# A change to a kernel

A Trainium2 kernel in Tile. Each change is traced through the code before it is run; then its result is given, and at the end why.

## The inputs

From the reference program:

~~~python
kernel_name = 'mk_metaformer_d2_conv_nchw128_e9d46f'
~~~

The reference program's inputs, by name, type and shape:

~~~text
x: float32 [4, 128, 64, 64]
L0_conv_Wq: float32 [128, 128]
L0_conv_bq: float32 [128]
L0_conv_Wk: float32 [128, 128]
L0_conv_bk: float32 [128]
L0_conv_Wv: float32 [128, 128]
L0_conv_bv: float32 [128]
L0_conv_Wo: float32 [128, 128]
L0_conv_bo: float32 [128]
L0_conv_off_dw_w: float32 [32, 1, 7, 7]
L0_conv_off_dw_b: float32 [32]
L0_conv_ln_w: float32 [32]
L0_conv_ln_b: float32 [32]
L0_conv_off_pw_w: float32 [2, 32]
L0_conv_rpe_w: float32 [128, 1, 3, 3]
L0_conv_rpe_b: float32 [128]
L0_ffn_W: float32 [128, 128]
L0_ffn_V: float32 [128, 128]
L0_ffn_gamma: float32 [128]
L0_ffn_beta: float32 [128]
L1_conv_W_in: float32 [8, 128, 512]
L1_conv_conv_w: float32 [8, 256, 4]
L1_conv_conv_b: float32 [8, 256]
L1_conv_W_xproj: float32 [8, 256, 40]
L1_conv_W_dt: float32 [8, 8, 256]
L1_conv_b_dt: float32 [8, 256]
L1_conv_A_log: float32 [8, 256, 16]
L1_conv_D_skip: float32 [8, 256]
L1_conv_W_out: float32 [8, 256, 128]
L1_conv_rms_w: float32 [8, 128]
L1_ffn_gate_w: float32 [64, 128]
L1_ffn_gate_b: float32 [64]
L1_ffn_weight1: float32 [64, 129, 512]
L1_ffn_weight2: float32 [64, 513, 128]
~~~

## The kernel

This version passes the check below. Parts that the changes do not touch are left out, as marked.

~~~python
from contextlib import ExitStack
import concourse.bass as bass
import concourse.tile as tile
from concourse import mybir
from concourse._compat import with_exitstack
from concourse.masks import make_identity
F32 = mybir.dt.float32
AF = mybir.ActivationFunctionType
ALU = mybir.AluOpType
AX = mybir.AxisListType
EXP_LN = "natural_log_exp_and_others"
PSUM = bass.MemoryType.PSUM
DRAM = bass.MemoryType.DRAM
P = 128
B = 4
H = W = 64
L = H * W
G = 4
HD = P // G
K = 7
BLK = 512
ROWS = BLK // W
NBLK = L // BLK
TC = 16
KR, KC = ROWS + K - 1, TC + K - 1
NKEY = KR * KC
CH_ROWS = (5, 5, 4)
CHK = CH_ROWS[0] * KC
NPAD = len(CH_ROWS) * CHK
DEPTH = 8
NH = 2
DI = NH * P
NS = 16
RK = 8
DC = 4
TL = 512
NCK = L // TL
E = 64
HID = 512
NHC = HID // P
RT = 128
V_BQ, V_BK, V_BV, V_BO, V_DWB, V_LNW, V_LNB, V_RPEB, V_GAMMA, V_BETA, V_GATEB, V_N = range(12)
class Ops:
    def __init__(self, nc, const):
        self.nc = nc
        self.ident = const.tile([P, P], F32, name="ident")
        make_identity(nc, self.ident)
        self.avg = const.tile([P, P], F32, name="avg")
        nc.vector.memset(self.avg, 1.0 / P)
        self.one = const.tile([P, 1], F32, name="one")
        nc.vector.memset(self.one, 1.0)
        self.eps5 = const.tile([P, 1], F32, name="eps5")
        nc.vector.memset(self.eps5, 1e-5)
        self.eps6 = const.tile([P, 1], F32, name="eps6")
        nc.vector.memset(self.eps6, 1e-6)
    def rstd(self, out, var, eps):
        self.nc.scalar.activation(out, var, AF.Ln, bias=eps)
        self.nc.scalar.activation(out, out, AF.Exp, scale=-0.5)
    def norm(self, out, x, n, avg, eps, work, psum, tag="mm"):
        nc = self.nc
        mean = psum.tile([P, n], F32, tag=tag, name="mean")
        nc.tensor.matmul(mean, avg, x, start=True, stop=True)
        xm = work.tile([P, n], F32, tag="xm", name="xm")
        nc.vector.tensor_tensor(xm, x, mean, ALU.subtract)
        sq = work.tile([P, n], F32, tag="sq", name="sq")
        nc.gpsimd.tensor_tensor(sq, xm, xm, ALU.mult)
        var = psum.tile([P, n], F32, tag=tag, name="var")
        nc.tensor.matmul(var, avg, sq, start=True, stop=True)
        r = work.tile([P, n], F32, tag="rstd", name="rstd")
# ... lines 70 to 75 left out
def rows(ap, a=ROWS):
    return ap.rearrange("p (a b) -> p a b", a=a)
def conv_layer(tc, ops, I, x1_d, wx_d, stats):
    nc = tc.nc
    with ExitStack() as ctx:
        c = ctx.enter_context(tc.tile_pool(name="l0c", bufs=1))
        big = ctx.enter_context(tc.tile_pool(name="l0big", bufs=1))
        w = ctx.enter_context(tc.tile_pool(name="l0w", bufs=2))
        ps = ctx.enter_context(tc.tile_pool(name="l0ps", bufs=3, space=PSUM))
        ps_l = ctx.enter_context(tc.tile_pool(name="l0psl", bufs=2, space=PSUM))
        ps_t = ctx.enter_context(tc.tile_pool(name="l0pst", bufs=2, space=PSUM))
        ps_a = ctx.enter_context(tc.tile_pool(name="l0psa", bufs=1, space=PSUM))
        vec = c.tile([P, V_N], F32, name="vec")
        nc.sync.dma_start(out=vec, in_=I["vec"])
        proj = c.tile([P, 5, P], F32, name="proj")
        nc.sync.dma_start(out=proj, in_=I["proj"])
        wq, wk, wv, wo, wf = (proj[:, i, :] for i in range(5))
        dww = c.tile([P, K * K], F32, name="dww")
        nc.sync.dma_start(out=dww, in_=I["dw"])
        rpe = c.tile([P, 9], F32, name="rpe")
        nc.sync.dma_start(out=rpe, in_=I["rpe"])
        offw = c.tile([P, 2, P], F32, name="offw")
        nc.sync.dma_start(out=offw, in_=I["offw"])
        mask = c.tile([P, 9, NKEY], F32, name="mask")
        nc.sync.dma_start(out=mask, in_=I["mask"])
        def col(i):
            return vec[:, i : i + 1]
        gavg = c.tile([P, P], F32, name="gavg")
# ... lines 104 to 106 left out
        rwo = c.tile([P, 9, P], F32, name="rwo")
        for t in range(9):
            nc.vector.tensor_scalar(rwo[:, t, :], wo, rpe[:, t : t + 1], None, ALU.mult)
        exps = [c.tile([P, NPAD], F32, name=f"exps{i}") for i in range(6)]
# ... lines 111 to 113 left out
        scale = HD**-0.5
        for b in range(B):
            xn = big.tile([P, H + 1, W + 1], F32, tag="xn", name="xn")
            nc.gpsimd.memset(xn[:, H, :], 0.0)
            nc.gpsimd.memset(xn[:, 0:H, W : W + 1], 0.0)
            qp = big.tile([P, H + 6, W + 6], F32, tag="qp", name="qp", bufs=2)
# ... lines 120 to 123 left out
            qt = big.tile([P, NBLK, W // TC, ROWS * TC], F32, tag="qt", name="qt")
            kt = big.tile([P, H, W], F32, tag="kt", name="kt")
            vt = big.tile([P, H, W], F32, tag="vt", name="vt")
            for i in range(NBLK):
                r = i * ROWS
                xb = w.tile([P, BLK], F32, tag="xb", name="xb")
                nc.sync.dma_start(out=xb, in_=I["x"][:, b, i * BLK : (i + 1) * BLK])
                ops.norm(xn[:, r : r + ROWS, 0:W], xb, BLK, ops.avg, ops.eps6, w, ps)
                pq = ps.tile([P, BLK], F32, tag="mm", name="pq")
# ... lines 133 to 143 left out
            for i in range(NBLK):
                r = i * ROWS
                acc = w.tile([P, BLK], F32, tag="acc", name="acc")
# ... lines 147 to 159 left out
                on = w.tile([P, BLK], F32, tag="on", name="on")
# ... lines 161 to 163 left out
                for ax in range(2):
                    po = ps.tile([P, BLK], F32, tag="mm", name="po")
                    nc.tensor.matmul(po, offw[:, ax, :], on, start=True, stop=True)
                    f = w.tile([P, BLK], F32, tag=f"frac{ax}", name="f")
# ... lines 168 to 172 left out
                for dy, eng in ((0, nc.gpsimd), (1, nc.vector)):
                    left = xn[:, r + dy : r + dy + ROWS, 0:W]
                    right = xn[:, r + dy : r + dy + ROWS, 1 : W + 1]
                    t = w.tile([P, BLK], F32, tag=f"lerp{dy}", name="t")
# ... lines 177 to 184 left out
                for wt, bias, to in ((wk, V_BK, kt), (wv, V_BV, vt)):
                    pk = ps.tile([P, BLK], F32, tag="mm", name="pk")
# ... lines 187 to 190 left out
            for i in range(NBLK):
                r = i * ROWS
                r0 = min(max(r - 3, 0), H - KR)
                sblk = w.tile([P, ROWS, W], F32, tag="sblk", name="sblk")
                for j in range(W // TC):
# ... lines 196 to 198 left out
                    vw = w.tile([P, KR, KC], F32, tag="vw", name="vw")
                    nc.gpsimd.tensor_copy(vw, vt[:, r0 : r0 + KR, c0 : c0 + KC])
                    vw = vw.rearrange("p a b -> p (a b)")
                    pv = ps_t.tile([P, 3, P], F32, tag="tr", name="pv")
                    vk = w.tile([P, 3, P], F32, tag="vk", name="vk")
# ... lines 204 to 211 left out
                    top = w.tile([P, G], F32, tag="top", name="top", bufs=3)
                    tot = w.tile([P, G], F32, tag="tot", name="tot", bufs=3)
                    pa = ps_a.tile([P, P], F32, tag="pa", name="pa")
                    for g in range(G):
                        ch = slice(g * HD, (g + 1) * HD)
                        pl = ps_l.tile([P, NKEY], F32, tag="pl", name="pl")
# ... lines 218 to 224 left out
                        lg = w.tile([P, NKEY], F32, tag="lg", name="lg")
# ... lines 226 to 242 left out
                        pt = ps_t.tile([P, 3, P], F32, tag="tr", name="pt")
# ... lines 244 to 247 left out
                        at = w.tile([P, 3, P], F32, tag="at", name="at")
# ... lines 249 to 258 left out
                    att = w.tile([P, P], F32, tag="att", name="att")
# ... lines 260 to 265 left out
                    pt = ps_t.tile([P, 3, P], F32, tag="tr", name="pt")
# ... lines 267 to 274 left out
                po = ps.tile([P, BLK], F32, tag="mm", name="po")
# ... lines 276 to 288 left out
                xr = w.tile([P, BLK], F32, tag="xb", name="xr")
                nc.sync.dma_start(out=xr, in_=I["x"][here])
                x1 = w.tile([P, BLK], F32, tag="x1", name="x1")
                nc.vector.scalar_tensor_tensor(x1, po, col(V_BO), xr, ALU.add, ALU.add)
                nc.sync.dma_start(out=x1_d[here], in_=x1)
                tn = w.tile([P, BLK], F32, tag="on", name="tn")
                ops.norm(tn, x1, BLK, ops.avg, ops.eps5, w, ps)
                pw = ps.tile([P, BLK], F32, tag="mm", name="pw")
                nc.tensor.matmul(pw, wf, tn, start=True, stop=True)
                wx = w.tile([P, BLK], F32, tag="wx", name="wx")
# ... lines 299 to 301 left out
def recurrence(tc, ops, I, stats, wx_d, x1_d, x2_d):
    nc = tc.nc
    with ExitStack() as ctx:
        c = ctx.enter_context(tc.tile_pool(name="rc", bufs=1))
        w = ctx.enter_context(tc.tile_pool(name="rw", bufs=3))
        ps = ctx.enter_context(tc.tile_pool(name="rps", bufs=2, space=PSUM))
        vt = c.tile([P, P], F32, name="vt")
        nc.sync.dma_start(out=vt, in_=I["V"])
        vec = c.tile([P, V_N], F32, name="vec")
        nc.sync.dma_start(out=vec, in_=I["vec"])
        mv = c.tile([P, 2], F32, name="mv")
        nc.vector.bn_aggr(mv, stats.rearrange("p n s -> p (n s)"))
        sc = c.tile([P, 1], F32, name="sc")
        ops.rstd(sc, mv[:, 1:2], ops.eps5)
        nc.vector.tensor_tensor(sc, sc, vec[:, V_GAMMA : V_GAMMA + 1], ALU.mult)
        sh = c.tile([P, 1], F32, name="sh")
        nc.vector.tensor_tensor(sh, mv[:, 0:1], sc, ALU.mult)
        nc.vector.tensor_tensor(sh, vec[:, V_BETA : V_BETA + 1], sh, ALU.subtract)
        y0 = c.tile([P, B], F32, name="y0")
        nc.vector.memset(y0, 0.0)
        before = y0
        for n in range(L // RT):
            here = (slice(None), slice(None), slice(n * RT, (n + 1) * RT))
            wx = w.tile([P, B, RT], F32, tag="wx", name="wx")
            nc.sync.dma_start(out=wx, in_=wx_d[here])
            x1 = w.tile([P, B, RT], F32, tag="x1", name="x1")
            nc.sync.dma_start(out=x1, in_=x1_d[here])
            nc.vector.tensor_scalar(wx, wx, sc, sh, ALU.mult, ALU.add)
            p = ps.tile([P, RT, B], F32, tag="p", name="p")
            nc.tensor.matmul(
                p, ops.ident, wx.rearrange("p b t -> p t b"), start=True, stop=False,
                skip_group_check=True,
            )
            y = w.tile([P, RT, B], F32, tag="y", name="y")
            for t in range(RT):
                nc.tensor.matmul(
                    p[:, t, :], vt, before, start=False, stop=True, skip_group_check=True
                )
                nc.scalar.activation(y[:, t, :], p[:, t, :], AF.Sigmoid)
                before = y[:, t, :]
            nc.gpsimd.tensor_tensor(x1, x1, y.rearrange("p t b -> p b t"), ALU.add)
            nc.sync.dma_start(out=x2_d[here], in_=x1)
W_MADE = NH * P
W_I, W_Z, W_X, W_DT = 0, DI, 2 * DI, 2 * DI + NH * P
W_OUT, W_GIVEN = 3 * DI + NH * P, 3 * DI + 2 * NH * P
def mamba_weights(tc, ops, I, made_d):
    nc = tc.nc
    with tc.tile_pool(name="mw", bufs=2) as w:
        skip = w.tile([P, DEPTH, NH], F32, name="skip", bufs=1)
        nc.sync.dma_start(out=skip, in_=I["m_skip"])
        for l in range(DEPTH):
            made = w.tile([P, W_MADE], F32, tag="made", name="made")
            for h in range(NH):
                nc.vector.tensor_scalar(
                    made[:, h * P : (h + 1) * P], ops.ident, skip[:, l, h : h + 1], None, ALU.mult
                )
            nc.sync.dma_start(out=made_d[l], in_=made)
class Body:
    def __init__(self, ck, l, b):
        self.ck, self.l, self.b = ck, l, b
        self.Cb = {}
def mamba(tc, ops, I, made_d, x2_d, x3_d):
    nc = tc.nc
    NSLOT = NS // 2 * NH
    NB = TL // P
    HQ = TL // 2
    with ExitStack() as ctx:
        c = ctx.enter_context(tc.tile_pool(name="mc", bufs=1))
        wp = ctx.enter_context(tc.tile_pool(name="mwp", bufs=2))
        w1 = ctx.enter_context(tc.tile_pool(name="mw1", bufs=1))
        w = ctx.enter_context(tc.tile_pool(name="mwk", bufs=2))
        dap = ctx.enter_context(tc.tile_pool(name="mda", bufs=4))
        hsp = ctx.enter_context(tc.tile_pool(name="mhs", bufs=5))
        cbp = ctx.enter_context(tc.tile_pool(name="mcb", bufs=8))
        up = ctx.enter_context(tc.tile_pool(name="mu", bufs=6))
        dr = ctx.enter_context(tc.tile_pool(name="mdr", bufs=4, space=DRAM))
        psf = ctx.enter_context(tc.tile_pool(name="mpf", bufs=2, space=PSUM))
        psx = ctx.enter_context(tc.tile_pool(name="mpx", bufs=2, space=PSUM))
        psy = ctx.enter_context(tc.tile_pool(name="mpy", bufs=1, space=PSUM))
        cb = c.tile([P, DEPTH, NH], F32, name="cb")
        nc.sync.dma_start(out=cb, in_=I["m_cb"])
        bdt = c.tile([P, DEPTH, NH], F32, name="bdt")
        nc.sync.dma_start(out=bdt, in_=I["m_bdt"])
        rmsw = c.tile([P, DEPTH], F32, name="rmsw")
        nc.sync.dma_start(out=rmsw, in_=I["m_rms"])
        A = c.tile([P, DEPTH, NH, NS], F32, name="A")
# ... lines 388 to 390 left out
        i64 = c.tile([P, 64], F32, name="i64")
        nc.vector.tensor_tensor(i64, ops.ident[:, 0:64], ops.ident[:, 64:P], ALU.add)
        taps = c.tile([P, DEPTH, NH, DC], F32, name="taps")
        nc.sync.dma_start(out=taps, in_=I["m_taps"])
        tail = c.tile([P, DEPTH, B, NH, DC - 1], F32, name="tail")
        nc.vector.memset(tail, 0.0)
        state = c.tile([P, DEPTH, B, NH, NS], F32, name="state")
        nc.vector.memset(state, 0.0)
        us = {}
        weights = {}
        def bank():
            return psf.tile([P, TL], F32, tag="f", name="f")
        def blocks(ap):
            return ap.rearrange("p (q b t) -> p b q t", q=2, b=NB)
        def load(l):
            made = wp.tile([P, W_MADE], F32, tag="made", name="made")
            nc.sync.dma_start(out=made, in_=made_d[l])
            given = wp.tile([P, W_GIVEN], F32, tag="given", name="given")
            nc.sync.dma_start(out=given, in_=I["m_given"][l])
            weights[l] = made, given
        def start_a(o):
            o.x2 = w1.tile([P, TL], F32, tag="x2", name="x2")
            nc.sync.dma_start(out=o.x2, in_=x2_d[:, o.b, o.ck * TL : (o.ck + 1) * TL])
        def start_b(o):
            mean = bank()
            nc.tensor.matmul(mean, ops.avg, o.x2, start=True, stop=True)
            o.xm = w1.tile([P, TL], F32, tag="xm", name="xm")
            nc.vector.tensor_tensor(o.xm, o.x2, mean, ALU.subtract)
        def start_c(o):
            sq = w1.tile([P, TL], F32, tag="sq", name="sq")
            nc.scalar.activation(sq, o.xm, AF.Square)
            o.var = bank()
            nc.tensor.matmul(o.var, ops.avg, sq, start=True, stop=True)
            rstd(o.var, ops.eps6)
        def start_d(o):
            us[o.b] = up.tile([P, TL], F32, tag="u", name="u")
            nc.vector.tensor_tensor(us[o.b], o.xm, o.var, ALU.mult)
        def rstd(v, eps):
            r = w1.tile([P, TL], F32, tag="r", name="r")
            nc.scalar.activation(r, v, AF.Ln, bias=eps)
            nc.scalar.activation(v, r, AF.Exp, scale=-0.5)
        def proj(o, h):
            if h == 0:
                o.made, o.given = weights[o.l]
                o.u = us[o.b]
                o.xc = w.tile([P, NH, TL], F32, tag="xc", name="xc")
                o.v = {}
            v = o.v[h] = bank()
            at = W_I + h * P
            nc.tensor.matmul(v, o.given[:, at : at + P], o.u, start=True, stop=True)
            nc.scalar.activation(
                o.xc[:, h, :], v, AF.Copy, scale=taps[:, o.l, h, DC - 1 : DC]
            )
        def tap(o, h, k):
            x, tl = o.xc[:, h, :], tail[:, o.l, o.b, h, :]
            t = taps[:, o.l, h, DC - 1 - k : DC - k]
            nc.vector.scalar_tensor_tensor(
                x[:, k:], o.v[h][:, : TL - k], t, x[:, k:], ALU.mult, ALU.add
            )
            nc.vector.scalar_tensor_tensor(
                x[:, :k], tl[:, DC - 1 - k :], t, x[:, :k], ALU.mult, ALU.add
            )
            if k == DC - 1:
                nc.vector.tensor_copy(tl, o.v[h][:, TL - k :])
        def silu(o):
            o.gate = w.tile([P, NH, TL], F32, tag="gate", name="gate")
            for h in range(NH):
                x = o.xc[:, h, :]
                nc.scalar.activation(x, x, AF.Silu, bias=cb[:, o.l, h : h + 1])
            for h in range(NH):
                pz = bank()
                at = W_Z + h * P
                nc.tensor.matmul(pz, o.given[:, at : at + P], o.u, start=True, stop=True)
                nc.scalar.activation(o.gate[:, h, :], pz, AF.Silu)
            nc.scalar.preload_act_table_set(EXP_LN)
        def xproj(o):
            pd = bank()
            for h in range(NH):
                at = W_X + h * P
                nc.tensor.matmul(
                    pd, o.given[:, at : at + P], o.xc[:, h, :], start=h == 0, stop=h == NH - 1
                )
            o.dbl = w1.tile([P, NB, 2, 64], F32, tag="dbl", name="dbl")
            nc.scalar.copy(o.dbl, blocks(pd))
            o.c_d = dr.tile([NS, TL], F32, tag="c_d", name="c_d")
            for q in range(2):
                nc.sync.dma_start(
                    out=o.c_d[:, q * HQ : (q + 1) * HQ].rearrange("s (n t) -> s n t", n=NB),
                    in_=o.dbl[RK + NS : RK + 2 * NS, :, q, :],
                )
        def give_c(o, sp):
            o.Cb[sp] = cbp.tile([P, 2, TL], F32, tag="Cb", name="Cb")
            nc.sync.dma_start(
                out=o.Cb[sp], in_=o.c_d[2 * sp : 2 * sp + 2].partition_broadcast(P)
            )
        def step_proj(o):
            o.pt = {}
            for h in range(NH):
                o.pt[h] = bank()
                at = W_DT + h * P
                nc.tensor.matmul(
                    blocks(o.pt[h]), o.given[:, at : at + P], o.dbl, start=True, stop=True
                )
        def softplus(o):
            o.dt = w.tile([P, NH, TL], F32, tag="dt", name="dt")
            e = w1.tile([P, NH, TL], F32, tag="yTs", name="e")
            lg = w1.tile([P, NH, TL], F32, tag="dtx", name="lg")
            for h in range(NH):
                nc.scalar.activation(e[:, h, :], o.pt[h], AF.Abs, bias=bdt[:, o.l, h : h + 1])
                nc.vector.tensor_scalar(
                    o.dt[:, h, :], o.pt[h], bdt[:, o.l, h : h + 1], 0.0, ALU.add, ALU.max
                )
            nc.scalar.activation(e, e, AF.Exp, scale=-1.0)
            nc.scalar.activation(lg, e, AF.Ln, bias=ops.one)
            nc.gpsimd.tensor_tensor(o.dt, o.dt, lg, ALU.add)
            nc.vector.tensor_scalar(lg, e, 1.0, 1.0, ALU.add, ALU.subtract)
            nc.gpsimd.tensor_tensor(e, e, lg, ALU.subtract)
            nc.gpsimd.tensor_tensor(o.dt, o.dt, e, ALU.add)
        def step_x(o):
            o.dtx = w1.tile([P, NH, TL], F32, tag="dtx", name="dtx")
            for h in range(NH):
                to = o.dtx[:, h, :].rearrange("p (n q t) -> p n q t", n=NB, q=2)
                nc.gpsimd.tensor_tensor(
                    to, blocks(o.dt[:, h, :]), blocks(o.xc[:, h, :]), ALU.mult
                )
        def turn(o, h):
            if h == 0:
                o.dtxT = w.tile([P, NH, NB, P], F32, tag="dtxT", name="dtxT")
            p = bank()
            for n in range(NB):
                nc.tensor.transpose(
                    p[:, n * P : (n + 1) * P],
                    o.dtx[:, h, n * P : (n + 1) * P],
                    ops.ident,
                )
            nc.scalar.copy(o.dtxT[:, h].rearrange("p n d -> p (n d)"), p)
        def turn_b(o):
            o.BT = bank()
            for n in range(NB):
                nc.tensor.transpose(
                    o.BT[:, n * P : (n + 1) * P],
                    o.dbl[:, n].rearrange("p q t -> p (q t)"),
                    ops.ident,
                )
        def diag(o, n):
            if n == 0:
                o.diag = w.tile([P, NB, NS // 2, 64, 2], F32, tag="diag", name="diag")
            for k in range(2):
                at = n * P + RK + k
                nc.vector.tensor_tensor(
                    o.diag[:, n, :, :, k],
                    o.BT[:, at : at + NS : 2].unsqueeze(2).to_broadcast([P, NS // 2, 64]),
                    i64.unsqueeze(1).to_broadcast([P, NS // 2, 64]),
                    ALU.mult,
                )
        def decay(o, j):
            sp, h = divmod(j, NH)
            if j == 0:
                o.dA = {}
            o.dA[j] = dap.tile([P, 2, TL], F32, tag="dA", name="dA")
            for k in range(2):
                s = 2 * sp + k
                nc.scalar.activation(
                    o.dA[j][:, k, :], o.dt[:, h, :], AF.Exp, scale=A[:, o.l, h, s : s + 1]
                )
        def inputs(o, j):
            sp, h = divmod(j, NH)
            if j == 0:
                o.dBx = {}
            o.dBx[j] = psx.tile([P, TL, 2], F32, tag="dBx", name="dBx")
            for n in range(NB):
                for q in range(2):
                    at = q * HQ + n * 64
                    row = slice(q * 64, (q + 1) * 64)
                    nc.tensor.matmul(
                        o.dBx[j][:, at : at + 64, :],
                        o.dtxT[row, h, n, :],
                        o.diag[row, n, sp],
                        start=True,
                        stop=True,
                    )
        def scan(o, j):
            sp, h = divmod(j, NH)
            if j == 0:
                o.hs = {}
            hs = o.hs[j] = hsp.tile([P, 2, TL], F32, tag="hs", name="hs")
            for k in range(2):
                s = 2 * sp + k
                nc.vector.tensor_tensor_scan(
                    hs[:, k, :],
                    o.dA[j][:, k, :],
                    o.dBx[j][:, :, k],
                    state[:, o.l, o.b, h, s : s + 1],
                    ALU.mult,
                    ALU.add,
                )
        def times_c(o, j):
            sp, h = divmod(j, NH)
            hs = o.hs[j]
            nc.gpsimd.tensor_copy(
                state[:, o.l, o.b, h, 2 * sp : 2 * sp + 2].unsqueeze(2), hs[:, :, TL - 1 : TL]
            )
            nc.gpsimd.tensor_tensor(hs, hs, o.Cb[sp], ALU.mult)
        def skips(o):
            o.yT = psy.tile([P, NH, NB, P], F32, tag="yT", name="yT")
            for h in range(NH):
                at = h * P
                for n in range(NB):
                    nc.tensor.matmul(
                        o.yT[:, h, n, :],
                        o.xc[:, h, n * P : (n + 1) * P],
                        o.made[:, at : at + P],
                        start=n == 0,
                        stop=True,
                        skip_group_check=True,
                    )
        def add_up(o, j):
            h = j % NH
            for k in range(2):
                for n in range(NB):
                    nc.tensor.matmul(
                        o.yT[:, h, n, :],
                        o.hs[j][:, k, n * P : (n + 1) * P],
                        ops.ident,
                        start=False,
                        stop=True,
                        is_transpose=True,
                        skip_group_check=True,
                    )
        def leave(o):
            o.yTs = w1.tile([P, NH, TL], F32, tag="yTs", name="yTs")
            for h in range(NH):
                nc.scalar.copy(o.yTs[:, h, :], o.yT[:, h].rearrange("p n d -> p (n d)"))
            o.y = w1.tile([P, NH, TL], F32, tag="y", name="y")
        def turn_back(o, h):
            p = bank()
            for n in range(NB):
                nc.tensor.transpose(p[:, n * P : (n + 1) * P], o.yTs[:, h, n * P : (n + 1) * P], ops.ident)
            nc.vector.tensor_tensor(o.y[:, h, :], p, o.gate[:, h, :], ALU.mult)
        def out_proj(o):
            po = bank()
            for h in range(NH):
                at = W_OUT + h * P
                nc.tensor.matmul(
                    po, o.given[:, at : at + P], o.y[:, h, :], start=h == 0, stop=h == NH - 1
                )
            o.sq = w1.tile([P, TL], F32, tag="sq", name="sq")
            nc.scalar.activation(o.sq, po, AF.Square)
            o.pos = w1.tile([P, TL], F32, tag="pos", name="pos")
            nc.scalar.activation(o.pos, po, AF.Copy, scale=rmsw[:, o.l : o.l + 1])
        def rms(o):
            o.pm = bank()
            nc.tensor.matmul(o.pm, ops.avg, o.sq, start=True, stop=True)
            rstd(o.pm, ops.eps5)
        def rms_u(o):
            us[o.b] = up.tile([P, TL], F32, tag="u", name="u")
            nc.vector.tensor_tensor(us[o.b], o.pos, o.pm, ALU.mult)
        def end(o):
            here = (slice(None), o.b, slice(o.ck * TL, (o.ck + 1) * TL))
            x3 = w1.tile([P, TL], F32, tag="x3", name="x3")
            nc.sync.dma_start(out=x3, in_=x2_d[here])
            nc.gpsimd.tensor_tensor(x3, x3, us[o.b], ALU.add)
            nc.sync.dma_start(out=x3_d[here], in_=x3)
        bodies = [Body(ck, l, b) for ck in range(NCK) for l in range(DEPTH) for b in range(B)]
        def get(i):
            return bodies[i] if 0 <= i < len(bodies) else None
        def front(n, j):
            if j == 0:
                proj(n, 0)
                tap(n, 0, 1)
            elif j == 1:
                tap(n, 0, 2)
                tap(n, 0, 3)
                proj(n, 1)
            elif j == 2:
                tap(n, 1, 1)
                tap(n, 1, 2)
            elif j == 3:
                tap(n, 1, 3)
            elif j == 5:
                silu(n)
            elif j == 6:
                xproj(n)
            elif j == 8:
                step_proj(n)
            elif j == 9:
                softplus(n)
            elif j == 10:
                turn_b(n)
                step_x(n)
            elif j == 12:
                turn(n, 0)
            elif j == 13:
                turn(n, 1)
            if 10 <= j <= 13:
                diag(n, j - 10)
            if 8 <= j:
                give_c(n, j - 8)
        def last(q, j):
            if j == 1:
                leave(q)
            elif j == 2:
                turn_back(q, 0)
            elif j == 4:
                turn_back(q, 1)
            elif j == 7:
                out_proj(q)
            elif j == 10:
                rms(q)
            elif j == 11:
                rms_u(q)
            elif j == 12 and q.l == DEPTH - 1:
                end(q)
        def begin(s, j):
            if j == 8:
                start_a(s)
            elif j == 13:
                start_b(s)
            elif j == 14:
                start_c(s)
            elif j == 15:
                start_d(s)
# ... lines 713 to 716 left out
        for j in range(NSLOT):
            front(bodies[0], j)
        decay(bodies[0], 0)
        decay(bodies[0], 1)
        inputs(bodies[0], 0)
        for i in range(len(bodies) + 1):
# ... lines 723 to 725 left out
            for j in range(NSLOT):
                if o is not None:
# ... lines 728 to 735 left out
                    scan(o, j)
# ... lines 737 to 746 left out
                if q is not None:
# ... lines 748 to 750 left out
                if s is not None and s.l == 0:
                    begin(s, j)
def experts(tc, ops, I, x3_d, out):
    nc = tc.nc
    NT = L // P
    with ExitStack() as ctx:
        c = ctx.enter_context(tc.tile_pool(name="ec", bufs=1))
        big = ctx.enter_context(tc.tile_pool(name="eb", bufs=1))
        w = ctx.enter_context(tc.tile_pool(name="ew", bufs=2))
        wt = ctx.enter_context(tc.tile_pool(name="ewt", bufs=4))
        ps = ctx.enter_context(tc.tile_pool(name="eps", bufs=4, space=PSUM))
        ps_t = ctx.enter_context(tc.tile_pool(name="epst", bufs=2, space=PSUM))
        gate = c.tile([P, 2, P], F32, name="gate")
        nc.sync.dma_start(out=gate, in_=I["gate"])
        vec = c.tile([P, V_N], F32, name="vec")
        nc.sync.dma_start(out=vec, in_=I["vec"])
        b1 = c.tile([P, NHC, E], F32, name="b1")
        nc.sync.dma_start(out=b1, in_=I["b1"])
        b2 = c.tile([P, E], F32, name="b2")
        nc.sync.dma_start(out=b2, in_=I["b2"])
        pooled = c.tile([P, E, B], F32, name="pooled")
        picks = [big.tile([P, L], F32, name=f"pick{i}") for i in range(B // 2)]
        for pr in range(B // 2):
            lg = big.tile([P, L], F32, tag="lg", name="lg")
            tok = [big.tile([P, NT, P], F32, tag=f"tok{i}", name="tok") for i in range(2)]
            for i in range(NBLK):
                pg = ps.tile([P, BLK], F32, tag="pg", name="pg", bufs=2)
                for k in range(2):
                    x3 = w.tile([P, BLK], F32, tag="x3", name="x3")
# ... lines 780 to 782 left out
                    t = w.tile([P, BLK], F32, tag="t", name="t")
                    ops.norm(t, x3, BLK, ops.avg, ops.eps5, w, ps, tag="mm")
                    nc.tensor.matmul(pg, gate[:, k, :], t, start=k == 0, stop=k == 1)
                    pt = ps_t.tile([P, 4, P], F32, tag="pt", name="pt")
# ... lines 787 to 792 left out
            top = w.tile([P, 8], F32, tag="top", name="top")
            nc.vector.max(out=top, in_=lg)
            neg = w.tile([P, 1], F32, tag="neg", name="neg")
            nc.vector.tensor_scalar(neg, top[:, 0:1], -1.0, None, ALU.mult)
            tot = w.tile([P, 1], F32, tag="tot", name="tot")
# ... lines 798 to 800 left out
            best = w.tile([P, 8], F32, tag="best", name="best")
            nc.vector.max(out=best, in_=lg)
            rest = big.tile([P, L], F32, tag="rest", name="rest")
            nc.vector.match_replace(out=rest, in_to_replace=best, in_values=lg, imm_value=0.0)
            nc.gpsimd.tensor_tensor(picks[pr], lg, rest, ALU.subtract)
            pk = big.tile([P, NT, P], F32, tag="pk", name="pk")
            for q in range(NT // 4):
                pt = ps_t.tile([P, 4, P], F32, tag="pt", name="pt")
# ... lines 809 to 812 left out
            for k in range(2):
                pp = ps.tile([P, E], F32, tag="mm", name="pp")
# ... lines 815 to 820 left out
        ohT = c.tile([P, B, E], F32, name="ohT")
        NE = 16
        for q in range(E // NE):
            ph = ps.tile([P, NE, NHC, B], F32, tag="mm", name="ph")
            for n in range(NE):
                e = q * NE + n
                w1 = wt.tile([P, HID], F32, tag="w1", name="w1")
# ... lines 828 to 833 left out
            hid = w.tile([P, NE, NHC, B], F32, tag="hid", name="hid")
# ... lines 835 to 842 left out
            po = ps.tile([P, NE, B], F32, tag="mm", name="po")
            for n in range(NE):
                e = q * NE + n
                w2 = wt.tile([P, NHC, P], F32, tag="w2", name="w2")
# ... lines 847 to 859 left out
        for pr in range(B // 2):
            pt = ps_t.tile([P, 4, P], F32, tag="pt", name="pt")
# ... lines 862 to 864 left out
            for k in range(2):
                b = 2 * pr + k
                oh = w.tile([P, P], F32, tag="oh", name="oh")
                nc.vector.memset(oh, 0.0)
                nc.vector.tensor_copy(oh[k * E : (k + 1) * E, :], pt[k * E : (k + 1) * E, 0, :])
                for i in range(NBLK):
                    here = (slice(None), b, slice(i * BLK, (i + 1) * BLK))
                    po = ps.tile([P, BLK], F32, tag="mm", name="po")
# ... lines 873 to 875 left out
                    x3 = w.tile([P, BLK], F32, tag="x3", name="x3")
# ... lines 877 to 880 left out
def tile_kernel(ctx: ExitStack, tc: tile.TileContext, I, out):
    nc = tc.nc
    const = ctx.enter_context(tc.tile_pool(name="const", bufs=1))
    dram = ctx.enter_context(tc.tile_pool(name="scratch", bufs=1, space=DRAM))
    nc.scalar.preload_act_table_set(EXP_LN)
    ops = Ops(nc, const)
    stats = const.tile([P, B * NBLK, 6], F32, name="stats")
    x1_d = dram.tile([P, B, L], F32, name="x1_d")
    x2_d = dram.tile([P, B, L], F32, name="x2_d")
    x3_d = dram.tile([P, B, L], F32, name="x3_d")
    wx_d = dram.tile([P, B, L], F32, name="wx_d")
    made_d = dram.tile([DEPTH, P, W_MADE], F32, name="made_d")
    mamba_weights(tc, ops, I, made_d)
    conv_layer(tc, ops, I, x1_d, wx_d, stats)
    recurrence(tc, ops, I, stats, wx_d, x1_d, x2_d)
    with tc.manual_schedule():
        mamba(tc, ops, I, made_d, x2_d, x3_d)
    experts(tc, ops, I, x3_d, out)
def attention_masks():
    import numpy as np
    def seen(first, count, window, size):
        start = min(max(first - K // 2, 0), size - window)
        q = np.arange(first, first + count)
        k = np.arange(start, start + window)
        lo = np.clip(q - K // 2, 0, size - K)[:, None]
        return (k[None] >= lo) & (k[None] < lo + K)
    r = [seen(f, ROWS, KR, H) for f in (0, ROWS, H - ROWS)]
    c = [seen(f, TC, KC, W) for f in (0, TC, W - TC)]
    m = np.stack([np.einsum("ak,bl->abkl", x, y).reshape(P, NKEY) for x in r for y in c], axis=1)
    return np.where(m, np.float32(0), np.float32(-1e30)).astype(np.float32)
def layouts(a):
    import numpy as np
    def halves(v):
        return np.moveaxis(v.reshape(DEPTH, NH, P, *v.shape[2:]), 2, 0)
# ... lines 915 to 923 left out
    vec += [np.tile(f[f"L0_conv_{n}"], G) for n in ("off_dw_b", "ln_w", "ln_b")]
    vec += [f["L0_conv_rpe_b"], f["L0_ffn_gamma"], f["L0_ffn_beta"], np.tile(f["L1_ffn_gate_b"], 2)]
    o["vec"] = np.stack(vec, axis=1)
    o["dw"] = np.tile(f["L0_conv_off_dw_w"].reshape(HD, K * K), (G, 1))
# ... lines 928 to 936 left out
    given = np.zeros((DEPTH, P, W_GIVEN), np.float32)
# ... lines 938 to 950 left out
    gate = np.zeros((P, 2, P), np.float32)
# ... lines 952 to 959 left out
def kernel(**inputs):
# ... lines 961 to 963 left out
    arrays, I = {}, {}
    for name, a in layouts(inputs).items():
        arrays[f"in_{name}_dram"] = a
        I[name] = nc.dram_tensor(f"in_{name}_dram", a.shape, F32, kind="ExternalInput").ap()
    out = nc.dram_tensor("out_dram", (P, B, L), F32, kind="ExternalOutput").ap()
# ... lines 969 to 973 left out
~~~

## The check

Each version is built for the chip and then run in the instruction-level simulator with its race detector on. The run must end, and the outputs must be finite and agree with the reference within bounds. A version can fail by a data race, a semaphore race, a deadlock, NaN or inf, wrong values, a read of memory that it has not written, or a refusal by the build. The simulator fills memory that was never written with NaN and refuses most reads of bytes that still belong to an earlier tile. Tile gives a tile its slot at its first write; tiles of one tag take their slots in the order in which the code first writes them, while other ready work may be reordered; a deadlock over slots is found when the kernel is built.

## Change 1, to the kernel above

~~~diff
--- before.py
+++ after.py
@@ -341,39 +341,27 @@
                 before = y[:, t, :]
             nc.gpsimd.tensor_tensor(x1, x1, y.rearrange("p t b -> p b t"), ALU.add)
             nc.sync.dma_start(out=x2_d[here], in_=x1)
-W_MADE = NH * P
 W_I, W_Z, W_X, W_DT = 0, DI, 2 * DI, 2 * DI + NH * P
 W_OUT, W_GIVEN = 3 * DI + NH * P, 3 * DI + 2 * NH * P
-def mamba_weights(tc, ops, I, made_d):
-    nc = tc.nc
-    with tc.tile_pool(name="mw", bufs=2) as w:
-        skip = w.tile([P, DEPTH, NH], F32, name="skip", bufs=1)
-        nc.sync.dma_start(out=skip, in_=I["m_skip"])
-        for l in range(DEPTH):
-            made = w.tile([P, W_MADE], F32, tag="made", name="made")
-            for h in range(NH):
-                nc.vector.tensor_scalar(
-                    made[:, h * P : (h + 1) * P], ops.ident, skip[:, l, h : h + 1], None, ALU.mult
-                )
-            nc.sync.dma_start(out=made_d[l], in_=made)
 class Body:
     def __init__(self, ck, l, b):
         self.ck, self.l, self.b = ck, l, b
         self.Cb = {}
-def mamba(tc, ops, I, made_d, x2_d, x3_d):
+def mamba(tc, ops, I, x2_d, x3_d):
     nc = tc.nc
     NSLOT = NS // 2 * NH
     NB = TL // P
     HQ = TL // 2
+    SP_B = NS // 2 - 1
     with ExitStack() as ctx:
         c = ctx.enter_context(tc.tile_pool(name="mc", bufs=1))
         wp = ctx.enter_context(tc.tile_pool(name="mwp", bufs=2))
         w1 = ctx.enter_context(tc.tile_pool(name="mw1", bufs=1))
         w = ctx.enter_context(tc.tile_pool(name="mwk", bufs=2))
         dap = ctx.enter_context(tc.tile_pool(name="mda", bufs=4))
-        hsp = ctx.enter_context(tc.tile_pool(name="mhs", bufs=5))
+        hsp = ctx.enter_context(tc.tile_pool(name="mhs", bufs=6))
         cbp = ctx.enter_context(tc.tile_pool(name="mcb", bufs=8))
-        up = ctx.enter_context(tc.tile_pool(name="mu", bufs=6))
+        up = ctx.enter_context(tc.tile_pool(name="mu", bufs=5))
         dr = ctx.enter_context(tc.tile_pool(name="mdr", bufs=4, space=DRAM))
         psf = ctx.enter_context(tc.tile_pool(name="mpf", bufs=2, space=PSUM))
         psx = ctx.enter_context(tc.tile_pool(name="mpx", bufs=2, space=PSUM))
@@ -392,7 +380,9 @@
         nc.vector.tensor_tensor(i64, ops.ident[:, 0:64], ops.ident[:, 64:P], ALU.add)
         taps = c.tile([P, DEPTH, NH, DC], F32, name="taps")
         nc.sync.dma_start(out=taps, in_=I["m_taps"])
-        tail = c.tile([P, DEPTH, B, NH, DC - 1], F32, name="tail")
+        skip = c.tile([P, DEPTH, NH], F32, name="skip")
+        nc.sync.dma_start(out=skip, in_=I["m_skip"])
+        tail = c.tile([P, DEPTH, B, NH, 2 * DC - 3], F32, name="tail")
         nc.vector.memset(tail, 0.0)
         state = c.tile([P, DEPTH, B, NH, NS], F32, name="state")
         nc.vector.memset(state, 0.0)
@@ -403,11 +393,9 @@
         def blocks(ap):
             return ap.rearrange("p (q b t) -> p b q t", q=2, b=NB)
         def load(l):
-            made = wp.tile([P, W_MADE], F32, tag="made", name="made")
-            nc.sync.dma_start(out=made, in_=made_d[l])
             given = wp.tile([P, W_GIVEN], F32, tag="given", name="given")
             nc.sync.dma_start(out=given, in_=I["m_given"][l])
-            weights[l] = made, given
+            weights[l] = given
         def start_a(o):
             o.x2 = w1.tile([P, TL], F32, tag="x2", name="x2")
             nc.sync.dma_start(out=o.x2, in_=x2_d[:, o.b, o.ck * TL : (o.ck + 1) * TL])
@@ -417,10 +405,9 @@
             o.xm = w1.tile([P, TL], F32, tag="xm", name="xm")
             nc.vector.tensor_tensor(o.xm, o.x2, mean, ALU.subtract)
         def start_c(o):
-            sq = w1.tile([P, TL], F32, tag="sq", name="sq")
-            nc.scalar.activation(sq, o.xm, AF.Square)
+            nc.scalar.activation(o.x2, o.xm, AF.Square)
             o.var = bank()
-            nc.tensor.matmul(o.var, ops.avg, sq, start=True, stop=True)
+            nc.tensor.matmul(o.var, ops.avg, o.x2, start=True, stop=True)
             rstd(o.var, ops.eps6)
         def start_d(o):
             us[o.b] = up.tile([P, TL], F32, tag="u", name="u")
@@ -429,31 +416,45 @@
             r = w1.tile([P, TL], F32, tag="r", name="r")
             nc.scalar.activation(r, v, AF.Ln, bias=eps)
             nc.scalar.activation(v, r, AF.Exp, scale=-0.5)
+        def edge(o):
+            o.edge = w.tile([P, NH, DC - 1], F32, tag="edge", name="edge")
+            part = w.tile([P, NH, DC - 1, DC - 1], F32, tag="part", name="part")
+            for h in range(NH):
+                tl = tail[:, o.l, o.b, h, :]
+                for k in range(DC - 1):
+                    nc.gpsimd.tensor_tensor(
+                        part[:, h, k, :],
+                        tl[:, k : k + DC - 1],
+                        taps[:, o.l, h, k : k + 1].to_broadcast([P, DC - 1]),
+                        ALU.mult,
+                    )
+            nc.gpsimd.tensor_tensor(o.edge, part[:, :, 0, :], part[:, :, 1, :], ALU.add)
+            nc.gpsimd.tensor_tensor(o.edge, o.edge, part[:, :, 2, :], ALU.add)
         def proj(o, h):
             if h == 0:
-                o.made, o.given = weights[o.l]
+                o.given = weights[o.l]
                 o.u = us[o.b]
                 o.xc = w.tile([P, NH, TL], F32, tag="xc", name="xc")
                 o.v = {}
             v = o.v[h] = bank()
             at = W_I + h * P
             nc.tensor.matmul(v, o.given[:, at : at + P], o.u, start=True, stop=True)
-            nc.scalar.activation(
-                o.xc[:, h, :], v, AF.Copy, scale=taps[:, o.l, h, DC - 1 : DC]
+            t = taps[:, o.l, h, DC - 1 : DC]
+            n = DC - 1
+            nc.scalar.activation(o.xc[:, h, n:], v[:, n:], AF.Copy, scale=t)
+            for k in range(n):
+                nc.scalar.activation(
+                    o.xc[:, h, k : k + 1], v[:, k : k + 1], AF.Identity, scale=t,
+                    bias=o.edge[:, h, k : k + 1],
+                )
+            nc.scalar.copy(tail[:, o.l, o.b, h, 0:n], v[:, TL - n :])
+        def tap(o, h, k):
+            x = o.xc[:, h, k:]
+            nc.vector.scalar_tensor_tensor(
+                x, o.v[h][:, : TL - k], taps[:, o.l, h, DC - 1 - k : DC - k], x, ALU.mult, ALU.add
             )
-        def tap(o, h, k):
-            x, tl = o.xc[:, h, :], tail[:, o.l, o.b, h, :]
-            t = taps[:, o.l, h, DC - 1 - k : DC - k]
-            nc.vector.scalar_tensor_tensor(
-                x[:, k:], o.v[h][:, : TL - k], t, x[:, k:], ALU.mult, ALU.add
-            )
-            nc.vector.scalar_tensor_tensor(
-                x[:, :k], tl[:, DC - 1 - k :], t, x[:, :k], ALU.mult, ALU.add
-            )
-            if k == DC - 1:
-                nc.vector.tensor_copy(tl, o.v[h][:, TL - k :])
         def silu(o):
-            o.gate = w.tile([P, NH, TL], F32, tag="gate", name="gate")
+            o.gate = w.tile([P, NH, TL], F32, tag="gate", name="gate", bufs=3)
             for h in range(NH):
                 x = o.xc[:, h, :]
                 nc.scalar.activation(x, x, AF.Silu, bias=cb[:, o.l, h : h + 1])
@@ -463,6 +464,11 @@
                 nc.tensor.matmul(pz, o.given[:, at : at + P], o.u, start=True, stop=True)
                 nc.scalar.activation(o.gate[:, h, :], pz, AF.Silu)
             nc.scalar.preload_act_table_set(EXP_LN)
+            o.xD = w1.tile([P, NH, TL], F32, tag="xD", name="xD")
+            for h in range(NH):
+                nc.scalar.activation(
+                    o.xD[:, h, :], o.xc[:, h, :], AF.Copy, scale=skip[:, o.l, h : h + 1]
+                )
         def xproj(o):
             pd = bank()
             for h in range(NH):
@@ -472,17 +478,22 @@
                 )
             o.dbl = w1.tile([P, NB, 2, 64], F32, tag="dbl", name="dbl")
             nc.scalar.copy(o.dbl, blocks(pd))
-            o.c_d = dr.tile([NS, TL], F32, tag="c_d", name="c_d")
+            o.c_d = dr.tile([2 * NS, TL], F32, tag="c_d", name="c_d")
             for q in range(2):
                 nc.sync.dma_start(
                     out=o.c_d[:, q * HQ : (q + 1) * HQ].rearrange("s (n t) -> s n t", n=NB),
-                    in_=o.dbl[RK + NS : RK + 2 * NS, :, q, :],
+                    in_=o.dbl[RK : RK + 2 * NS, :, q, :],
                 )
         def give_c(o, sp):
             o.Cb[sp] = cbp.tile([P, 2, TL], F32, tag="Cb", name="Cb")
             nc.sync.dma_start(
-                out=o.Cb[sp], in_=o.c_d[2 * sp : 2 * sp + 2].partition_broadcast(P)
+                out=o.Cb[sp], in_=o.c_d[NS + 2 * sp : NS + 2 * sp + 2].partition_broadcast(P)
             )
+            if sp == SP_B:
+                o.Bb = w.tile([P, 2, TL], F32, tag="Bb", name="Bb")
+                nc.sync.dma_start(
+                    out=o.Bb, in_=o.c_d[2 * sp : 2 * sp + 2].partition_broadcast(P)
+                )
         def step_proj(o):
             o.pt = {}
             for h in range(NH):
@@ -494,7 +505,7 @@
         def softplus(o):
             o.dt = w.tile([P, NH, TL], F32, tag="dt", name="dt")
             e = w1.tile([P, NH, TL], F32, tag="yTs", name="e")
-            lg = w1.tile([P, NH, TL], F32, tag="dtx", name="lg")
+            lg = w1.tile([P, NH, TL], F32, tag="y", name="lg")
             for h in range(NH):
                 nc.scalar.activation(e[:, h, :], o.pt[h], AF.Abs, bias=bdt[:, o.l, h : h + 1])
                 nc.vector.tensor_scalar(
@@ -532,31 +543,35 @@
                     o.dbl[:, n].rearrange("p q t -> p (q t)"),
                     ops.ident,
                 )
-        def diag(o, n):
-            if n == 0:
-                o.diag = w.tile([P, NB, NS // 2, 64, 2], F32, tag="diag", name="diag")
+        def diag(o, n, k):
+            if n == 0 and k == 0:
+                o.diag = w.tile([P, NB, SP_B, 64, 2], F32, tag="diag", name="diag")
+            at = n * P + RK + k
+            nc.vector.tensor_tensor(
+                o.diag[:, n, :, :, k],
+                o.BT[:, at : at + 2 * SP_B : 2].unsqueeze(2).to_broadcast([P, SP_B, 64]),
+                i64.unsqueeze(1).to_broadcast([P, SP_B, 64]),
+                ALU.mult,
+            )
+        def exps(o, j):
+            sp, h = divmod(j, NH)
             for k in range(2):
-                at = n * P + RK + k
-                nc.vector.tensor_tensor(
-                    o.diag[:, n, :, :, k],
-                    o.BT[:, at : at + NS : 2].unsqueeze(2).to_broadcast([P, NS // 2, 64]),
-                    i64.unsqueeze(1).to_broadcast([P, NS // 2, 64]),
-                    ALU.mult,
+                n = 2 * sp + k
+                nc.scalar.activation(
+                    o.dA[j][:, k, :], o.dt[:, h, :], AF.Exp, scale=A[:, o.l, h, n : n + 1]
                 )
         def decay(o, j):
-            sp, h = divmod(j, NH)
             if j == 0:
-                o.dA = {}
-            o.dA[j] = dap.tile([P, 2, TL], F32, tag="dA", name="dA")
-            for k in range(2):
-                s = 2 * sp + k
-                nc.scalar.activation(
-                    o.dA[j][:, k, :], o.dt[:, h, :], AF.Exp, scale=A[:, o.l, h, s : s + 1]
-                )
+                o.dA, o.dBx, o.hs = {}, {}, {}
+            if j // NH != SP_B:
+                o.dA[j] = dap.tile([P, 2, TL], F32, tag="dA", name="dA")
+                exps(o, j)
         def inputs(o, j):
             sp, h = divmod(j, NH)
-            if j == 0:
-                o.dBx = {}
+            if sp == SP_B:
+                o.dA[j] = psx.tile([P, 2, TL], F32, tag="dBx", name="dAp")
+                exps(o, j)
+                return
             o.dBx[j] = psx.tile([P, TL, 2], F32, tag="dBx", name="dBx")
             for n in range(NB):
                 for q in range(2):
@@ -569,17 +584,29 @@
                         start=True,
                         stop=True,
                     )
+        def times_b(o, j):
+            sp, h = divmod(j, NH)
+            o.hs[j] = hsp.tile([P, 2, TL], F32, tag="hs", name="hs")
+            dtx = o.dtx[:, h, :].rearrange("p (n q t) -> p q n t", n=NB, q=2)
+            for k in range(2):
+                nc.gpsimd.tensor_tensor(
+                    o.hs[j][:, k, :].rearrange("p (q n t) -> p q n t", n=NB, q=2),
+                    o.Bb[:, k, :].rearrange("p (q n t) -> p q n t", n=NB, q=2),
+                    dtx,
+                    ALU.mult,
+                )
         def scan(o, j):
             sp, h = divmod(j, NH)
-            if j == 0:
-                o.hs = {}
-            hs = o.hs[j] = hsp.tile([P, 2, TL], F32, tag="hs", name="hs")
+            if sp == SP_B:
+                hs = o.hs[j]
+            else:
+                hs = o.hs[j] = hsp.tile([P, 2, TL], F32, tag="hs", name="hs")
             for k in range(2):
                 s = 2 * sp + k
                 nc.vector.tensor_tensor_scan(
                     hs[:, k, :],
                     o.dA[j][:, k, :],
-                    o.dBx[j][:, :, k],
+                    hs[:, k, :] if sp == SP_B else o.dBx[j][:, :, k],
                     state[:, o.l, o.b, h, s : s + 1],
                     ALU.mult,
                     ALU.add,
@@ -594,14 +621,14 @@
         def skips(o):
             o.yT = psy.tile([P, NH, NB, P], F32, tag="yT", name="yT")
             for h in range(NH):
-                at = h * P
                 for n in range(NB):
                     nc.tensor.matmul(
                         o.yT[:, h, n, :],
-                        o.xc[:, h, n * P : (n + 1) * P],
-                        o.made[:, at : at + P],
+                        o.xD[:, h, n * P : (n + 1) * P],
+                        ops.ident,
                         start=n == 0,
                         stop=True,
+                        is_transpose=True,
                         skip_group_check=True,
                     )
         def add_up(o, j):
@@ -657,49 +684,51 @@
         def front(n, j):
             if j == 0:
                 proj(n, 0)
+            elif j == 1:
                 tap(n, 0, 1)
-            elif j == 1:
+            elif j == 2:
                 tap(n, 0, 2)
+            elif j == 3:
                 tap(n, 0, 3)
                 proj(n, 1)
-            elif j == 2:
+            elif j == 4:
                 tap(n, 1, 1)
                 tap(n, 1, 2)
-            elif j == 3:
+            elif j == 5:
                 tap(n, 1, 3)
-            elif j == 5:
+            elif j == 6:
                 silu(n)
-            elif j == 6:
+            elif j == 7:
                 xproj(n)
-            elif j == 8:
+            elif j == 9:
                 step_proj(n)
-            elif j == 9:
+            elif j == 10:
                 softplus(n)
-            elif j == 10:
                 turn_b(n)
+            elif j == 12:
                 step_x(n)
-            elif j == 12:
+            elif j == 14:
                 turn(n, 0)
-            elif j == 13:
                 turn(n, 1)
-            if 10 <= j <= 13:
-                diag(n, j - 10)
+            if 11 <= j <= 14:
+                diag(n, j - 11, 0)
+                diag(n, j - 11, 1)
             if 8 <= j:
                 give_c(n, j - 8)
         def last(q, j):
             if j == 1:
                 leave(q)
-            elif j == 2:
+            elif j == 7:
                 turn_back(q, 0)
-            elif j == 4:
+            elif j == 8:
                 turn_back(q, 1)
-            elif j == 7:
+            elif j == 11:
                 out_proj(q)
-            elif j == 10:
+            elif j == 15:
                 rms(q)
-            elif j == 11:
+            elif j == NSLOT:
                 rms_u(q)
-            elif j == 12 and q.l == DEPTH - 1:
+            elif j == NSLOT + 1 and q.l == DEPTH - 1:
                 end(q)
         def begin(s, j):
             if j == 8:
@@ -714,12 +743,14 @@
         for s in bodies[0:2]:
             for j in range(NSLOT):
                 begin(s, j)
+        edge(bodies[0])
         for j in range(NSLOT):
             front(bodies[0], j)
+        edge(bodies[1])
         decay(bodies[0], 0)
         decay(bodies[0], 1)
         inputs(bodies[0], 0)
-        for i in range(len(bodies) + 1):
+        for i in range(len(bodies) + 2):
             o, n, q, s = get(i), get(i + 1), get(i - 1), get(i + 2)
             if o is not None and o.b == 1 and i + 3 < len(bodies):
                 load((o.l + 1) % DEPTH)
@@ -733,6 +764,8 @@
                         inputs(o, j + 1)
                     elif n is not None:
                         inputs(n, 0)
+                    if (j + 3) // NH == SP_B:
+                        times_b(o, j + 3)
                     scan(o, j)
                     times_c(o, j)
                     if j == 2:
@@ -744,12 +777,17 @@
                         add_up(o, j - 2)
                 if q is not None and j < 2:
                     add_up(q, NSLOT - 2 + j)
+                if j < 2 and get(i - 2) is not None:
+                    last(get(i - 2), NSLOT + j)
                 if q is not None:
                     last(q, j)
                 if n is not None:
                     front(n, j)
-                if s is not None and s.l == 0:
-                    begin(s, j)
+                if s is not None:
+                    if s.l == 0:
+                        begin(s, j)
+                    if j == 14:
+                        edge(s)
 def experts(tc, ops, I, x3_d, out):
     nc = tc.nc
     NT = L // P
@@ -889,12 +927,10 @@
     x2_d = dram.tile([P, B, L], F32, name="x2_d")
     x3_d = dram.tile([P, B, L], F32, name="x3_d")
     wx_d = dram.tile([P, B, L], F32, name="wx_d")
-    made_d = dram.tile([DEPTH, P, W_MADE], F32, name="made_d")
-    mamba_weights(tc, ops, I, made_d)
     conv_layer(tc, ops, I, x1_d, wx_d, stats)
     recurrence(tc, ops, I, stats, wx_d, x1_d, x2_d)
     with tc.manual_schedule():
-        mamba(tc, ops, I, made_d, x2_d, x3_d)
+        mamba(tc, ops, I, x2_d, x3_d)
     experts(tc, ops, I, x3_d, out)
 def attention_masks():
     import numpy as np
~~~

### Trace

1. The diff, hunk by hunk.
- `mamba_weights`, `W_MADE`, `made_d` and the `made` tiles are removed. `SP_B = 7` is added, `hsp` goes 5→6 and `up` 6→5.
- `skip` becomes a constant tile. `tail` widens from 3 to 5 columns. `load` stores only `given`.
- `start_c` squares into `o.x2`. The new `edge` uses tags `edge` and `part`. `proj` and `tap` are reworked.
- `gate` gets 3 buffers, and `xD` is new in `w1`.
- `c_d` holds 32 rows and `Bb` is new. The `lg` of `softplus` moves from tag `dtx` to tag `y`.
- `diag` covers 7 pairs. Pair 7 (j=14, 15) takes its decay from PSUM (tag `dBx`) and its input from `times_b`.
- `skips` transposes `xD`.
- `front` and `last` slots move, the tail of `last` runs two iterations later, and the main loop gets one more trip.

2. Do the convolution's boundary values survive? The old code added `tl[3-k+j]*taps[3-k]` to column j<k. The new `edge` gives column j the sum over m=0..2 of `tl[m+j]*taps[m]`. Terms with m+j≥3 read columns 3 and 4, which only the memset writes (zero), because `proj` writes `0:n` with n=3. The sums are equal. `tail` for one (l,b) is written 32 bodies earlier, and `edge(s)` at j=14 precedes the `proj` of that body in the next iteration. Bodies 0 and 1 get theirs in the prologue, so every `o.edge` exists before its read.

3. Are columns 0..2 of `xc` written before `tap`? Three one-column Identity activations write them and the Copy writes 3:512. `tap` k then adds `v[:512-k]` to `x[k:]`. `bias` and `scale` are both [P,1] SBUF operands, which ACTIVATE takes. Complete.

4. The `psf` banks (2) in program order:
- j0 `v0` lives to `tap(0,3)` at j3, before `proj(n,1)`; `v1` lives to j5.
- The `pz`, `turn_back` and `pd` banks of j6 to j8 are each evacuated in their own call.
- j9 `pt0`, `pt1` live to `softplus` at j10; `turn_b` comes after.
- `BT` lives j10 to j14. Beside it there is one of `po` (j11), `mean` (j13) or a turn bank (j14).
- j14 `var` follows the last `diag` and lives to j15, beside `pm`. `pm` lives to the next j0, where `rms_u` precedes `proj`.

The maximum is two.

5. `psx` (2 slots of two banks): `inputs(o,j+1)` comes before `scan(j)`, so two tiles live. `dAp` 14 is made at slot 13 and `dAp` 15 at slot 14; at slot 15 the next body's `dBx[0]` joins `dAp` 15. `psf` 2 + `psx` 4 + `psy` 2 gives 8 banks.

6. `times_b` runs for j+3=14, 15, at slots 11 and 12. Live `hs` at slot 12: 10, 11, 14, 15, 12, five of six. Tile 14 is last read by `add_up(q,14)` at the next j0, and tile 15 at j1 before `leave`. `Bb` is loaded at slot 15 of the previous iteration. `dtx` (one buffer) is last read by `times_b(o,15)` in slot 12, and `step_x(n)` comes later in that slot. Both GpSimd inputs are in SBUF.

7. Is the time order right in `times_b`? `step_x` stores `dtx` as (n q t); the view `p q n t` restores natural order. `c_d` columns are q*256+n*64+t, natural. B occupies dbl rows 8..23, now `c_d` rows 0..15; C occupies rows 16..31, read through `NS + 2 * sp`. Values agree with the old product.

8. The scan for pair 7 reads `dA` from PSUM and `hs` from SBUF. The Trainium skill's PSUM page limits a VectorE instruction to one PSUM tensor input, and this has one. Its output coincides element for element with its second input; each element is read before its own result exists, so no shifted overlap arises.

9. `skips`: old output `xc.T @ diag(skip)`, new output the transpose of `xc*skip`. `start=n==0` clears the bank of that h, the other three blocks find clear bits and overwrite, and fp32 `add_up` accumulates. Two bytes-per-element effects do not apply to fp32.

10. Other lifetimes.
- `gate`: at j6 three bodies live (q until j8, o, n), and there are three buffers.
- `sq`: `out_proj` j11 to `rms` j15; `start_c` no longer takes the tag.
- `xD`: j6 to the next j2.
- `given` of layer l-1: last read by `out_proj` in iteration 4l, and the load comes at 4l+1.
- `us[b]`: `rms_u(m)` in iteration m+2 at j0, `end` at j1, `start_d` of m+4 at j15, `proj` of m+4 in iteration m+3.

Few `u` tiles overlap, well under five. The last body's `rms_u` and `end` run at i=len+1, which `range(len(bodies) + 2)` reaches.

11. Tag `y`, one buffer. `turn_back(q,0)` first writes `q.y` at j7, and `out_proj(q)` reads it at j11. At j10 `lg = w1.tile([P, NH, TL], F32, tag="y", name="lg")` is first written by the Ln activation. So the Ln must wait for a TensorE read that stands later in the text. Is that a cycle?
- ScalarE stops at the Ln, VectorE at `tensor_scalar(lg, ...)`, GpSimd at the add of `lg`.
- TensorE next has `turn_b(n)`. Its bank needs `pt` read by Abs and by the max `tensor_scalar`, both ahead of the Ln.
- Then `inputs(o,12)` needs `scan(10)`, issued in slot 10 before `softplus`. `add_up(o,9)` needs `times_c(9)`, a slot 9 GpSimd instruction.
- Then `out_proj`: `po` takes the other former `pt` bank; `q.y` was completed by VectorE at j8; `given` is loaded.

Nothing TensorE needs stands behind the Ln, so its matmuls release `y`. With queues ordered per engine this is a stall. A builder placing instructions in one strict global order would find no slot here; the printed lines do not say what `manual_schedule` does, and lines 739 to 743 are hidden.

12. SBUF in bytes per partition, with 32-byte padding.
- const 1888 and `mc` 7136 give 9024; `wp` 10240.
- `w1`: 7×2048 + 4×4096 = 30720.
- `w`: four double tags 32768, `gate` 12288, `diag` 28672, `edge` and `part` 256, together 73984.
- `dap` 16384, `hsp` 24576, `cbp` 32768, `up` 10240.

The total is 207936 against about 212,800, so about 4,900 bytes remain.

13. Weighing. Values, banks, slots and space close. The riskiest new access is `lg` on tag `y` at j10 against `out_proj(q)` at j11. It closes only because TensorE reaches `out_proj` without needing anything behind the Ln. If slots are granted strictly in text order, the build stops with a deadlock, which is the main alternative. The forecast is a pass with modest confidence.

Verdict before the run: it passes the check (chance of passing: 57 in 100).

### Result

The version passed the check.

## Why change 1 passed

A near version deadlocked:

~~~text
DeadlockException: Deadlock detected!
Tile sq_25113 (needed by I-25114, InstActivation from kernel.py::409) is waiting for a slot of tag 'sq' (without tag= or offset=, a tile's tag is its name) of pool 'mw1' (bufs=1); all of that tag's slots are held by sq_25013.
If the tiles on a line above must be live at the same time, raise bufs= for their tag or give some of them another tag.
  line 1006, in kernel: with tile.TileContext(nc) as tc:
~~~

From that version to this one:

~~~diff
--- before.py
+++ after.py
@@ -406,8 +406,7 @@
             nc.vector.tensor_tensor(o.xm, o.x2, mean, ALU.subtract)
         def start_c(o):
-            sq = w1.tile([P, TL], F32, tag="sq", name="sq")
-            nc.scalar.activation(sq, o.xm, AF.Square)
+            nc.scalar.activation(o.x2, o.xm, AF.Square)
             o.var = bank()
-            nc.tensor.matmul(o.var, ops.avg, sq, start=True, stop=True)
+            nc.tensor.matmul(o.var, ops.avg, o.x2, start=True, stop=True)
             rstd(o.var, ops.eps6)
         def start_d(o):
~~~

`w1` has `bufs=1`, so tag `sq` has one slot. This change moves `out_proj(q)`, which writes `o.sq`, to j=11, and `rms(q)`, whose matmul reads it, to j=15. `start_c(s)` stays at j=14, between them.

In the near version `start_c` wrote its own `sq` there. The first case is i=1: s is layer 0, b=3, and q is body 0. That Square needed the slot, which the `rms` matmul had still to release. TensorE, however, reaches the `start_c` matmul first, and that matmul reads the blocked Square's result. Each therefore waits for the other. The message names this tag, pool, `bufs=1` and an `InstActivation` as the waiter; that the holder `sq_25013` comes from `out_proj` is likely, read from the code.

`nc.scalar.activation(o.x2, o.xm, AF.Square)` takes no new slot. `start_b` has already read `o.x2` for the mean and for `xm`, and the variance matmul is its last reader before the next `start_a`.

In the kernel before the change, `out_proj` at j=7 and `rms` at j=10 both preceded `start_c`, so one slot sufficed. The rule comes from the message and the code: a first write waits until an earlier tile's readers release the slot, and those readers must not be queued behind that write's dependants.

On a chip. No chip run of this version is shown, and a pass in the simulator leaves that open.

The trace in hindsight. The forecast was right. Step 10 decided it: "`out_proj` j11 to `rms` j15; `start_c` no longer takes the tag" is the line the near run tests, though step 13 ranked `lg` on tag `y` as riskier. The byte total recounts to 207936, with about 4,900 bytes left. The pass settles step 11's doubt about the build: `lg` may wait for `out_proj`, since TensorE gets there without anything behind the Ln. Among the steps that leaned on what is not printed are step 10's last read of `xD`, whose `skips` call is not printed, and step 11, on what `manual_schedule` does.

To carry over. When calls are moved between slots of a hand-ordered pipeline, list for each single-buffer tag every writer that now falls between another tile's write and its last read, and check whether that reader is queued behind the writer's dependants on the same engine.
